# A change to a kernel

A Trainium2 kernel in Tile. Each change is traced through the code before it is run; then its result is given, and at the end why.

## The inputs

From the reference program:

~~~python
kernel_name = 'mk_xattn_ffn_d2_seqx_r8_b64c0d'
~~~

The reference program's inputs, by name, type and shape:

~~~text
x: float32 [16, 128, 256]
fside_S2_0: float32 [128]
ctx_2048: float32 [16, 128, 256]
L0_xattn_k: float32 [16, 256]
L0_ffn_W: float32 [256, 256]
L0_ffn_bias: float32 [256]
L0_ffn_rw1: float32 [64, 256]
L0_ffn_rb1: float32 [64]
L0_ffn_rw2: float32 [32, 64]
L0_ffn_rb2: float32 [32]
L0_ffn_A: float32 [16, 16, 256]
L0_ffn_B: float32 [16, 256, 16]
L0_ffn_gates: float32 [16]
L1_xattn_wq: float32 [256, 256]
L1_xattn_bq: float32 [256]
L1_xattn_wkv: float32 [512, 256]
L1_xattn_bkv: float32 [512]
L1_xattn_wp: float32 [256, 256]
L1_xattn_bp: float32 [256]
L1_ffn_router_w: float32 [32, 256]
L1_ffn_expert_bias: float32 [32]
L1_ffn_gate_w: float32 [32, 128, 256]
L1_ffn_up_w: float32 [32, 128, 256]
L1_ffn_down_w: float32 [32, 256, 128]
L1_ffn_shared_gate_w: float32 [128, 256]
L1_ffn_shared_up_w: float32 [128, 256]
L1_ffn_shared_down_w: float32 [256, 128]
~~~

## The kernel

This version passes the check below.

~~~python
from contextlib import ExitStack
import concourse.bass as bass
import concourse.tile as tile
from concourse import mybir
from concourse.masks import make_identity
from concourse._compat import with_exitstack
F32 = mybir.dt.float32
U32 = mybir.dt.uint32
I32 = mybir.dt.int32
ET = mybir.EngineType
AF = mybir.ActivationFunctionType
ALU = mybir.AluOpType
AX = mybir.AxisListType
P = 128
B = 16
S = 128
D = 256
NC2 = D // P
NH = 8
NF = S // NH
G = 4
NG = B // G
GT = G * S
E0, R0 = 16, 16
RH = 64
HEADS, DH = 16, 16
HW = 32
E1, TOPK, HID = 32, 4, 128
T = B * S
NDYN = T * TOPK // P - 1
NBLK = E1 + NDYN
RB = T // P
NRB = E1 * RB + 1
ZB = 4
XW = D + 2
NO_ROW = 2 * T * TOPK
EPS = 1e-5
ROUND = 12582912.0
RSQRT_BITS = float(0x5F3759DF)
@with_exitstack
def kernel_body(
    ctx: ExitStack,
    tc: tile.TileContext,
    x,
    ctxT,
    kpad,
    skip,
    rw1T,
    rb1,
    rw2T,
    rb2,
    gates,
    AT,
    WT,
    BT,
    bias0,
    wq,
    bq,
    wkvT,
    bk,
    bv,
    wp,
    bp,
    rwT,
    ebias,
    moe_w,
    out,
):
    nc = tc.nc
    V, A, PE, GP = nc.vector, nc.scalar, nc.tensor, nc.gpsimd
    keep = ctx.enter_context(tc.tile_pool(name="keep", bufs=1))
    psum = {}
    def open_psum(name, **banks):
        if psum:
            psum.pop("pool").__exit__(None, None, None)
        pool = tc.tile_pool(name=name, bufs=1, space=bass.MemoryType.PSUM, reuse_waits="tile")
        psum.update(pool=pool, tiles=pool.__enter__(), banks=banks)
    def bank(tag, name):
        return psum["tiles"].tile([P, 512], F32, tag=tag, name=name, bufs=psum["banks"][tag])
    def ps_a(name):
        return bank("a", name)
    def ps_b(name):
        return bank("b", name)
    def ps_c(name):
        return bank("c", name)
    open_psum("ps_conv", a=4, b=2, c=2)
    flip = [0]
    def evacuate(dst, src):
        flip[0] ^= 1
        if flip[0]:
            V.tensor_copy(dst, src)
        else:
            A.copy(dst, src)
    ident = keep.tile([P, P], F32, name="ident")
    make_identity(nc, ident)
    flipped = keep.tile([P, P], F32, name="flipped")
    GP.memset(flipped, 0.0)
    GP.affine_select(
        out=flipped, in_=flipped, compare_op=ALU.not_equal, fill=1.0,
        base=1 - P, pattern=[[1, P]], channel_multiplier=1,
    )
    minus_round = keep.tile([P, 1], F32, name="minus_round")
    GP.memset(minus_round, -ROUND)
    iota_u = keep.tile([P, E1], U32, name="iota_u")
    GP.iota(iota_u, pattern=[[1, E1]], base=0, channel_multiplier=0)
    iota_f = keep.tile([P, E1], F32, name="iota_f")
    V.tensor_copy(iota_f, iota_u)
    tri = keep.tile([P, P], F32, name="tri")
    GP.memset(tri, 1.0)
    GP.affine_select(
        out=tri, in_=tri, compare_op=ALU.is_gt, fill=0.0,
        base=0, pattern=[[1, P]], channel_multiplier=-1,
    )
    ones = keep.tile([P, P], F32, name="ones")
    GP.memset(ones, 1.0)
    upto = keep.tile([E1, 2, E1], F32, name="upto")
    GP.memset(upto, 1.0)
    GP.affine_select(
        out=upto[:, 0, :], in_=upto[:, 0, :], compare_op=ALU.is_ge, fill=0.0,
        base=0, pattern=[[1, E1]], channel_multiplier=-1,
    )
    V.tensor_copy(upto[:, 1, :], ident[:E1, :E1])
    row0 = keep.tile([P, E1], F32, name="row0")
    V.tensor_scalar(row0, iota_f, float(T), None, ALU.mult)
    full = keep.tile([P, RB - 1], F32, name="full")
    V.tensor_scalar(full, iota_f[:, 1:RB], float(P), None, ALU.mult)
    part_u = keep.tile([P, 1], U32, name="part_u")
    GP.iota(part_u, pattern=[[0, 1]], base=0, channel_multiplier=1)
    part_f = keep.tile([P, 1], F32, name="part_f")
    V.tensor_copy(part_f, part_u)
    def layernorm_stats(src, n, pool, name):
        mv = pool.tile([P, n, 2], F32, tag="ln_mv", name=f"mv_{name}")
        for j in range(n):
            st = pool.tile([P, 6], F32, tag="ln_st", name=f"st_{name}_{j}", bufs=4)
            V.bn_stats(st, src[:, j, :])
            V.bn_aggr(mv[:, j, :], st)
        hv = pool.tile([P, n], F32, tag="ln_hv", name=f"hv_{name}")
        V.tensor_scalar(hv, mv[:, :, 1], EPS, None, ALU.add)
        rs = pool.tile([P, n], F32, tag="ln_rs", name=f"rs_{name}")
        V.tensor_scalar(rs.bitcast(I32), hv.bitcast(I32), -0.5, RSQRT_BITS, ALU.mult, ALU.add)
        V.tensor_scalar(hv, hv, -0.5, None, ALU.mult)
        nb = pool.tile([P, n], F32, tag="ln_nb", name=f"nb_{name}")
        for _ in range(3):
            V.tensor_tensor(nb, rs, rs, ALU.mult)
            V.tensor_tensor(nb, nb, hv, ALU.mult)
            V.scalar_tensor_tensor(rs, nb, 1.5, rs, ALU.add, ALU.mult)
        V.scalar_tensor_tensor(nb, mv[:, :, 0], -1.0, rs, ALU.mult, ALU.mult)
        return rs, nb
    def normalize(dst, src, n, rs, nb):
        for j in range(n):
            A.activation(
                dst[:, j, :], src[:, j, :], AF.Identity, bias=nb[:, j : j + 1], scale=rs[:, j : j + 1]
            )
    def layernorm(dst, src, n, pool, name):
        rs, nb = layernorm_stats(src, n, pool, name)
        normalize(dst, src, n, rs, nb)
    def transpose_two(dst, src, j0, name, copy=None):
        pt = ps_b(f"pt_{name}_{j0}")
        ptv = pt.rearrange("p (j c s) -> p j c s", j=2, c=NC2)
        for j in range(2):
            for c in range(NC2):
                PE.transpose(ptv[:, j, c, :], src[:, j0 + j, c * P : (c + 1) * P], ident)
        (copy or evacuate)(dst[:, :, j0 : j0 + 2, :].rearrange("p c j s -> p j c s"), ptv)
    def transpose_pair(dst, src, name):
        for j0 in range(0, src.shape[1], 2):
            transpose_two(dst, src, j0, name)
    def quantize(dst, src, n, pool, name):
        am = pool.tile([P, n], F32, tag="q_am", name=f"am_{name}")
        V.tensor_reduce(am, src, AX.X, ALU.max, apply_absolute_value=True)
        sc = pool.tile([P, n], F32, tag="q_sc", name=f"sc_{name}")
        V.tensor_scalar(sc, am, 1.0 / 127.0, 1e-8, ALU.mult, ALU.max)
        rs = pool.tile([P, n], F32, tag="q_rs", name=f"rsc_{name}")
        V.reciprocal(rs, sc)
        for j in range(n):
            V.tensor_scalar(dst[:, j, :], src[:, j, :], rs[:, j : j + 1], ROUND, ALU.mult, ALU.add)
        return sc
    def unquantize(dst, n, sc):
        for j in range(n):
            V.tensor_scalar(
                dst[:, j, :], dst[:, j, :], ROUND, sc[:, j : j + 1], ALU.subtract, ALU.mult
            )
    xs_dram = tc.dram_tile([NRB * P, XW], F32, name="xs_dram")
    ys_dram = tc.dram_tile([T * TOPK, D], F32, name="ys_dram")
    x1 = [keep.tile([P, G, D], F32, name=f"x1_{g}") for g in range(NG)]
    rows_i = keep.tile([P, B, TOPK], I32, name="rows_i")
    hit = keep.tile([P, B, E1], F32, name="hit")
    before = keep.tile([P, B + 1, E1], F32, name="before")
    V.memset(before[:, 0, :], 0.0)
    result_u = keep.tile([P, B, TOPK], U32, name="result_u")
    GP.iota(result_u, pattern=[[P * TOPK, B], [1, TOPK]], base=0, channel_multiplier=TOPK)
    mid_pool = tc.tile_pool(name="mid", bufs=1)
    mid = mid_pool.__enter__()
    kTs = [mid.tile([P, NC2, 2, GT], F32, name=f"kT_{i}") for i in range(2)]
    vas = [mid.tile([P, G, HEADS, HW], F32, name=f"va_{i}") for i in range(2)]
    cT = mid.tile([P, NC2, B, S], F32, name="cT")
    cTf = cT.rearrange("p c b s -> p c (b s)")
    wkv_sb = mid.tile([P, NC2, 2 * D], F32, name="wkv_sb")
    bv_bc = mid.tile([P, D], F32, name="bv_bc")
    with tc.tile_pool(name="conv", bufs=1) as cp:
        xs = []
        for g in range(NG):
            t = cp.tile([P, G, D], F32, name=f"xs_{g}")
            nc.sync.dma_start(t, x[g * G : (g + 1) * G].rearrange("b s d -> s b d"))
            xs.append(t)
        HB = B // 2
        for hf in range(2):
            cols = slice(hf * HB * S, (hf + 1) * HB * S)
            A.dma_start(cTf[:, :, cols], ctxT[:, cols].rearrange("(c p) t -> p c t", p=P))
        tt = cp.tile([P, NF, D], F32, name="tt")
        row = kpad.shape[1]
        for f in range(0, NF, 2):
            tr = cp.tile([P, 2, D], F32, tag="tr", name=f"tr_{f}", bufs=3)
            nc.sync.dma_start(tr, bass.AP(kpad.tensor, f * row, [[1, P], [row, 2], [1, D]]))
            pt = ps_c(f"ptt_{f}")
            PE.matmul(pt, flipped, tr.rearrange("p f l -> p (f l)"), start=True, stop=True)
            evacuate(tt[:, f : f + 2, :].rearrange("p f l -> p (f l)"), pt)
        skip_bc = cp.tile([P, S], F32, name="skip_bc")
        A.dma_start(skip_bc, skip.partition_broadcast(P))
        def load(src, shape, name, pool=keep, eng=None):
            t = pool.tile(shape, F32, name=name)
            (eng or nc.sync).dma_start(t, src)
            return t
        chunked = "(c p) o -> p c o"
        nc.sync.dma_start(wkv_sb, wkvT.rearrange(chunked, p=P))
        bk_sb = load(bk, [P, NC2], "bk_sb")
        nc.sync.dma_start(bv_bc, bv.partition_broadcast(P))
        rw1_sb = load(rw1T.rearrange(chunked, p=P), [P, NC2, RH], "rw1_sb")
        rb1_sb = load(rb1, [RH, 1], "rb1_sb")
        rw2_sb = load(rw2T, [RH, E0], "rw2_sb")
        rb2_bc = load(rb2.partition_broadcast(P), [P, E0], "rb2_bc")
        gates_bc = load(gates.partition_broadcast(P), [P, E0], "gates_bc")
        at_sb = load(AT.rearrange(chunked, p=P), [P, NC2, E0 * R0], "at_sb")
        wt_sb = load(WT.rearrange(chunked, p=P), [P, NC2, D], "wt_sb")
        bt_sb = load(BT.rearrange(chunked, p=P), [P, NC2, D], "bt_sb")
        bias0_bc = load(bias0.partition_broadcast(P), [P, D], "bias0_bc")
        bq_sb = load(bq, [P, NC2], "bq_sb")
        bp_bc = load(bp.partition_broadcast(P), [P, D], "bp_bc")
        rw_sb = load(rwT.rearrange(chunked, p=P), [P, NC2, E1], "rw_sb")
        eb_bc = load(ebias.partition_broadcast(P), [P, E1], "eb_bc")
        rbg = keep.tile([P, E0], F32, name="rbg")
        GP.tensor_tensor(rbg, rb2_bc, gates_bc, ALU.add)
        odd = cp.tile([P, 1], U32, name="odd")
        V.tensor_scalar(odd, part_u, DH, None, ALU.bitwise_and)
        kq = keep.tile([P, 2], F32, name="kq")
        V.tensor_scalar(kq[:, 1:2], odd, 0.25 / DH, None, ALU.mult)
        V.tensor_scalar(kq[:, 0:1], kq[:, 1:2], -1.0, 0.25, ALU.mult, ALU.add)
        bkq = keep.tile([P, NC2, 2], F32, name="bkq")
        for i in range(2):
            V.tensor_scalar(bkq[:, :, i], bk_sb, kq[:, i : i + 1], None, ALU.mult)
        zero = cp.tile([P, 2 * XW], F32, name="zero")
        GP.memset(zero, 0.0)
        for e in range(E1):
            rows = xs_dram[e * T : e * T + ZB * P]
            nc.sync.dma_start(
                rows.rearrange("(m p n) d -> p m (n d)", p=P, n=2),
                zero.unsqueeze(1).to_broadcast([P, ZB // 2, 2 * XW]),
            )
        nc.sync.dma_start(xs_dram[E1 * T :], zero[:, :XW])
        vT = cp.tile([P, NC2, B, S], F32, name="vT")
        for g in range(NG):
            xn = cp.tile([P, G, D], F32, tag="xn1", name=f"xn1_{g}", bufs=2)
            layernorm(xn, xs[g], G, cp, f"a{g}")
            transpose_pair(vT[:, :, g * G : (g + 1) * G, :], xn, f"v{g}")
        oT = cp.tile([P, NC2, B, S], F32, name="oT")
        cube = [P, HB, NH, NH]
        for hf in range(2):
            bs = slice(hf * HB, (hf + 1) * HB)
            for f in range(NF):
                ch = slice(f * NH, (f + 1) * NH)
                kv = []
                for c in range(NC2):
                    t = cp.tile([P, 512], F32, tag=f"kv{c}", name=f"kv{c}_{hf}_{f}", bufs=3)
                    GP.tensor_tensor(
                        t.rearrange("p (b j i) -> p b j i", b=HB, j=NH),
                        vT[:, c, bs, ch].unsqueeze(2).to_broadcast(cube),
                        cT[:, c, bs, ch].unsqueeze(3).to_broadcast(cube),
                        ALU.mult,
                    )
                    kv.append(t)
                y = [ps_a(f"y{c}_{hf}_{f}") for c in range(NC2)]
                PE.matmul(y[0], tt[:, f, 0:P], kv[0], start=True, stop=True)
                PE.matmul(y[1], tt[:, f, P:D], kv[0], start=True, stop=False)
                PE.matmul(y[1], tt[:, f, 0:P], kv[1], start=False, stop=True)
                for c in range(NC2):
                    pr = cp.tile([P, 512], F32, tag="pr", name=f"pr{c}_{hf}_{f}", bufs=3)
                    prv = pr.rearrange("p (b j i) -> p b j i", b=HB, j=NH)
                    V.tensor_tensor(
                        prv,
                        y[c].rearrange("p (b j i) -> p b j i", b=HB, j=NH),
                        cT[:, c, bs, ch].unsqueeze(2).to_broadcast(cube),
                        ALU.mult,
                    )
                    V.tensor_reduce(oT[:, c, bs, ch], prv, AX.X, ALU.add)
            for c in range(NC2):
                flat = [P, HB, S]
                t1 = cp.tile(flat, F32, tag="sk1", name=f"sk1_{hf}_{c}", bufs=1)
                GP.tensor_tensor(t1, vT[:, c, bs, :], cT[:, c, bs, :], ALU.mult)
                GP.tensor_tensor(t1, t1, skip_bc.unsqueeze(1).to_broadcast(flat), ALU.mult)
                sk = cp.tile([P, HB * NF], F32, tag="sk", name=f"sk_{hf}_{c}", bufs=2)
                V.tensor_reduce(
                    sk, t1.rearrange("p b (f i) -> p (b f) i", i=NH), AX.X, ALU.add
                )
                t2 = cp.tile([P, HB * NF, NH], F32, tag="sk2", name=f"sk2_{hf}_{c}", bufs=1)
                GP.tensor_tensor(
                    t2,
                    cT[:, c, bs, :].rearrange("p b (f j) -> p (b f) j", j=NH),
                    sk.unsqueeze(2).to_broadcast([P, HB * NF, NH]),
                    ALU.mult,
                )
                ov = oT[:, c, bs, :].rearrange("p b (f j) -> p (b f) j", j=NH)
                GP.tensor_tensor(ov, ov, t2, ALU.add)
            for b0 in range(hf * HB, (hf + 1) * HB, 2):
                po = ps_b(f"po_{b0}")
                pov = po.rearrange("p (j c l) -> p j c l", j=2, c=NC2)
                for j in range(2):
                    for c in range(NC2):
                        PE.transpose(pov[:, j, c, :], oT[:, c, b0 + j, :], ident)
                g, j0 = divmod(b0, G)
                V.tensor_tensor(
                    x1[g][:, j0 : j0 + 2, :],
                    xs[g][:, j0 : j0 + 2, :],
                    po.rearrange("p (j d) -> p j d", j=2),
                    ALU.add,
                )
    sync_dep = mybir.DependencyInfo(mybir.DependencyClass.Sync, mybir.DependencyReason.DATA)
    scatters, results = [], []
    def apart(ins, group, done):
        tc.declare_no_dep(ins, group=group, reason="disjoint rows")
        tc.add_to_no_dep_group(group, ins)
        done.append(ins)
    def after(ins, done):
        for d in done:
            tc.add_manual_dep(ins, d.name, sync_dep, reason="rows of all")
    at_pool = tc.tile_pool(name="at", bufs=2, reuse_waits="tile")
    gw = at_pool.__enter__()
    rt_pool = tc.tile_pool(name="rt", bufs=2, side="right", reuse_waits="tile")
    rt = rt_pool.__enter__()
    for t in vas:
        GP.memset(t, 0.0)
        GP.memset(t[:, :, :, DH : DH + 1], 1.0)
    wsh = rt.tile([P, moe_w.shape[2]], F32, name="wsh", bufs=1)
    nc.sync.dma_start(wsh, moe_w[E1])
    acc = x1
    open_psum("ps_groups", s=3, b=2, v=1, c=2)
    def onehot(dst, idx, n, name):
        V.tensor_tensor(
            dst,
            iota_f[:, :n].unsqueeze(1).to_broadcast([P, G, n]),
            idx.unsqueeze(2).to_broadcast([P, G, n]),
            ALU.is_equal,
        )
    def top8(src, name, pool):
        n = src.shape[1]
        mx = pool.tile([P, n, 8], F32, tag="mx", name=f"mx_{name}")
        ix = pool.tile([P, n, 8], U32, tag="ix", name=f"ix_{name}")
        for j in range(n):
            V.max(mx[:, j, :], src[:, j, :])
            V.max_index(ix[:, j, :], mx[:, j, :], src[:, j, :])
        ixf = pool.tile([P, n, 8], F32, tag="ixf", name=f"ixf_{name}")
        V.tensor_copy(ixf, ix)
        return mx, ixf
    wdT = {nm: keep.tile([P, NC2, NC2, P], F32, name=f"{nm}_dT") for nm in ("wq", "wp")}
    wqdT, wpdT = [wdT[nm].rearrange("p c o s -> p c (o s)") for nm in ("wq", "wp")]
    def quantized_weights():
        for i, (nm, src) in enumerate((("wq", wq), ("wp", wp))):
            w = rt.tile([P, NC2, D], F32, tag=f"gu{i}", name=f"{nm}_sb", bufs=1)
            nc.sync.dma_start(w, src.rearrange("(c p) o -> p c o", p=P))
            wd = rt.tile([P, NC2, D], F32, tag="pick", name=f"{nm}_d", bufs=1)
            yield
            sc = quantize(wd, w, NC2, gw, nm)
            yield
            unquantize(wd, NC2, sc)
            yield
            yield
            transpose_pair(wdT[nm], wd, nm)
            yield
    def keys_values(t4):
        cols = slice(t4 * GT, (t4 + 1) * GT)
        for o in range(NC2):
            pk = ps_c(f"pk_{t4}_{o}")
            for c in range(NC2):
                PE.matmul(
                    pk, wkv_sb[:, c, o * P : (o + 1) * P], cTf[:, c, cols],
                    start=(c == 0), stop=(c == NC2 - 1),
                )
            V.tensor_scalar(
                kTs[t4 % 2][:, o, 0, :], pk, kq[:, 0:1], bkq[:, o, 0:1], ALU.mult, ALU.add
            )
            A.activation(
                kTs[t4 % 2][:, o, 1, :], pk, AF.Identity, bias=bkq[:, o, 1:2], scale=kq[:, 1:2]
            )
            yield
        for b in range(t4 * G, (t4 + 1) * G):
            pv = ps_c(f"pv_{b}")
            for c in range(NC2):
                PE.matmul(
                    pv[:, :D], cT[:, c, b, :], wkv_sb[:, c, D : 2 * D],
                    start=(c == 0), stop=(c == NC2 - 1),
                )
            V.tensor_tensor(
                vas[t4 % 2][:, b % G, :, 0:DH],
                pv[:, :D].rearrange("p (h d) -> p h d", d=DH),
                bv_bc.rearrange("p (h d) -> p h d", d=DH),
                ALU.add,
            )
            yield
    def prepare(g):
        xn = gw.tile([P, G, D], F32, tag="xn", name=f"xn2_{g}")
        rs, nb = layernorm_stats(x1[g], G, gw, f"b{g}")
        yield
        normalize(xn, x1[g], G, rs, nb)
        GP.tensor_tensor(x1[g], x1[g], bias0_bc.unsqueeze(1).to_broadcast([P, G, D]), ALU.add)
        yield
        xT = gw.tile([P, NC2, G, S], F32, tag="xT", name=f"xT2_{g}")
        yield
        for j0 in range(0, G, 2):
            transpose_two(xT, xn, j0, f"f{g}", A.copy)
            yield
        xTf = xT.rearrange("p c j s -> p c (j s)")
        ph = ps_c(f"ph_{g}")
        for c in range(NC2):
            PE.matmul(ph[:RH, :], rw1_sb[:, c, :], xTf[:, c, :], start=(c == 0), stop=(c == NC2 - 1))
        hT = gw.tile([RH, GT], F32, tag="hT", name=f"hT_{g}")
        A.activation(hT, ph[:RH, :], AF.Silu, bias=rb1_sb)
        yield
        yield
        pl = ps_c(f"pl_{g}")
        plv = pl[:, : G * E0].rearrange("p (j e) -> p j e", j=G)
        for j in range(G):
            PE.matmul(plv[:, j, :], hT[:, j * S : (j + 1) * S], rw2_sb, start=True, stop=True)
        small = [P, G, E0]
        lg = gw.tile(small, F32, tag="lg0", name=f"lg0_{g}")
        V.tensor_tensor(lg, plv, rbg.unsqueeze(1).to_broadcast(small), ALU.add)
        yield
        mx, ixf = top8(lg, f"r{g}", gw)
        yield
        df = gw.tile([P, G], F32, tag="df", name=f"df_{g}")
        V.tensor_tensor(df, mx[:, :, 1], mx[:, :, 0], ALU.subtract)
        e2 = gw.tile([P, G], F32, tag="e2", name=f"e2_{g}")
        A.activation(e2, df, AF.Exp)
        yield
        c1 = gw.tile([P, G], F32, tag="c1", name=f"c1_{g}")
        V.tensor_scalar(c1, e2, 1.0, None, ALU.add)
        V.reciprocal(c1, c1)
        c2 = gw.tile([P, G], F32, tag="c2", name=f"c2_{g}")
        V.tensor_tensor(c2, e2, c1, ALU.mult)
        co = gw.tile(small, F32, tag="co", name=f"co_{g}")
        oh = gw.tile(small, F32, tag="oh0", name=f"oh0_{g}")
        onehot(co, ixf[:, :, 0], E0, "co")
        V.tensor_tensor(co, co, c1.unsqueeze(2).to_broadcast(small), ALU.mult)
        onehot(oh, ixf[:, :, 1], E0, "oh")
        V.tensor_tensor(oh, oh, c2.unsqueeze(2).to_broadcast(small), ALU.mult)
        V.tensor_tensor(co, co, oh, ALU.add)
        wxs = {}
        for j0 in range(0, G, 2):
            pa = ps_c(f"pa_{g}_{j0}")
            pav = pa.rearrange("p (j e r) -> p j e r", j=2, e=E0)
            for j in range(2):
                for c in range(NC2):
                    PE.matmul(
                        pa[:, j * D : (j + 1) * D], xT[:, c, j0 + j, :], at_sb[:, c, :],
                        start=(c == 0), stop=(c == NC2 - 1),
                    )
            wx = gw.tile([P, 2, E0, R0], F32, tag="wx", name=f"wx_{g}_{j0}")
            V.tensor_tensor(
                wx, pav, co[:, j0 : j0 + 2, :].unsqueeze(3).to_broadcast([P, 2, E0, R0]), ALU.mult
            )
            wxs[j0] = wx
            yield
        yield
        for j0 in range(0, G, 2):
            wxT = gw.tile([P, NC2, 2, S], F32, tag="wxT", name=f"wxT_{g}_{j0}")
            transpose_two(wxT, wxs[j0].rearrange("p j e r -> p j (e r)"), 0, f"w{g}_{j0}", A.copy)
            yield
            pf = ps_c(f"pf_{g}_{j0}")
            for j in range(2):
                o = pf[:, j * D : (j + 1) * D]
                for c in range(NC2):
                    PE.matmul(o, xT[:, c, j0 + j, :], wt_sb[:, c, :], start=(c == 0), stop=False)
                for c in range(NC2):
                    PE.matmul(o, wxT[:, c, j, :], bt_sb[:, c, :], start=False, stop=(c == NC2 - 1))
            V.tensor_tensor(
                x1[g][:, j0 : j0 + 2, :], x1[g][:, j0 : j0 + 2, :],
                pf.rearrange("p (j d) -> p j d", j=2), ALU.add,
            )
            yield
        xn = gw.tile([P, G, D], F32, tag="xn", name=f"xn3_{g}")
        rs, nb = layernorm_stats(x1[g], G, gw, f"c{g}")
        yield
        normalize(xn, x1[g], G, rs, nb)
        GP.tensor_tensor(x1[g], x1[g], bp_bc.unsqueeze(1).to_broadcast([P, G, D]), ALU.add)
        yield
        yield
        sc = quantize(xn, xn, G, gw, f"x{g}")
        yield
        unquantize(xn, G, sc)
        yield
        yield
        xT = gw.tile([P, NC2, G, S], F32, tag="xT", name=f"xT3_{g}")
        for j0 in range(0, G, 2):
            transpose_two(xT, xn, j0, f"q{g}", A.copy)
            yield
        yield
        qT = gw.tile([P, NC2, GT], F32, tag="qT", name=f"qT_{g}", bufs=3)
        for o in range(NC2):
            pq = ps_c(f"pq_{g}_{o}")
            for c in range(NC2):
                PE.matmul(
                    pq, wqdT[:, c, o * P : (o + 1) * P], xT[:, c].rearrange("p j s -> p (j s)"),
                    start=(c == 0), stop=(c == NC2 - 1),
                )
            A.activation(qT[:, o, :], pq, AF.Identity, bias=bq_sb[:, o : o + 1])
        ready[g] = qT
        yield
    ready = {}
    def attention():
        n_steps = 4 * B
        exs, pts, eTs, pvs, ods, scs = {}, {}, {}, {}, {}, {}
        ss = {}
        for n in range(n_steps + 8):
            if n < n_steps:
                b, r = divmod(n, 4)
                g, j = divmod(b, G)
                if r % 2 == 0:
                    seq = slice(j * S, (j + 1) * S)
                    for i in range(2):
                        ss[n + i] = bank("s", f"s_{n + i}")
                    for c in range(NC2):
                        for i in range(2):
                            rows = slice((r + i) * HW, (r + i + 1) * HW)
                            PE.matmul(
                                ss[n + i][:, c * 2 * S : (c + 1) * 2 * S].rearrange("p (h m) -> p h m", h=2),
                                ready[g][rows, c, seq], kTs[g % 2][rows, c, :, seq],
                                start=True, stop=True, tile_position=((r + i) * HW, 0),
                            )
                sc = ss.pop(n)
                scv = sc.rearrange("p (a m) -> p a m", a=4)
                nm = gw.tile([P, 4], F32, tag="nm", name=f"nm_{n}", bufs=4)
                V.tensor_reduce(nm, scv, AX.X, ALU.max)
                ex = gw.tile([P, 4, S], F32, tag="ex", name=f"ex_{n}", bufs=4)
                V.tensor_tensor(
                    ex, scv, nm.unsqueeze(2).to_broadcast([P, 4, S]), ALU.subtract
                )
                A.activation(ex, ex, AF.Exp)
                exs[n] = ex
            m = n - 2
            if 0 <= m < n_steps:
                ex = exs.pop(m)
                pt = ps_b(f"pe_{m}")
                for a in range(4):
                    PE.transpose(pt[:, a * S : (a + 1) * S], ex[:, a, :], ident)
                eT = gw.tile([P, 4, S], F32, tag="eT", name=f"eT_{m}", bufs=3)
                A.copy(eT.rearrange("p a n -> p (a n)"), pt)
                eTs[m] = eT
            m = n - 3
            if 0 <= m < n_steps:
                b, r = divmod(m, 4)
                if r == 0:
                    pvs[b] = bank("v", f"pav_{b}")
                eT = eTs.pop(m)
                g, j = divmod(b, G)
                for a in range(4):
                    PE.matmul(
                        pvs[b][a * HW : (a + 1) * HW, r * S : (r + 1) * S],
                        vas[g % 2][:, j, a // 2 * NH + r * 2 + a % 2, :], eT[:, a, :], start=True, stop=True,
                        tile_position=(0, a * HW),
                    )
                if r == 3:
                    oh = gw.tile([P, 4, S], F32, tag="oh", name=f"oh_{b}", bufs=1)
                    A.copy(oh.rearrange("p r n -> p (r n)"), pvs.pop(b))
                    ods[b] = oh
            m = n - 4
            if 0 <= m < n_steps and m % 4 == 3:
                b = m // 4
                oh = ods.pop(b)
                po = ps_c(f"po_{b}")
                for r in range(4):
                    PE.transpose(po[:, r * S : (r + 1) * S], oh[:, r, :], ident)
                pov = po.rearrange("p (h d) -> p h d", d=HW)
                rd = gw.tile([P, HEADS], F32, tag="rd", name=f"rd_{b}")
                V.reciprocal(rd, pov[:, :, DH])
                ob = gw.tile([P, 1, D], F32, tag="ob", name=f"ob_{b}")
                V.tensor_tensor(
                    ob.rearrange("p one (h d) -> p (one h) d", d=DH), pov[:, :, 0:DH],
                    rd.unsqueeze(2).to_broadcast([P, HEADS, DH]), ALU.mult,
                )
                ods[b] = gw.tile([P, 1, D], F32, tag="od", name=f"od_{b}")
                scs[b] = quantize(ods[b], ob, 1, gw, f"o{b}")
            m = n - 6
            if 0 <= m < n_steps and m % 4 == 3:
                b = m // 4
                od = ods.pop(b)
                pt = ps_b(f"pot_{b}")
                for c in range(NC2):
                    PE.transpose(pt[:, c * P : (c + 1) * P], od[:, 0, c * P : (c + 1) * P], ident)
                oTb = gw.tile([P, NC2, S], F32, tag="oTb", name=f"oTb_{b}")
                A.activation(
                    oTb.rearrange("p c n -> p (c n)"), pt[:, :D], AF.Identity, bias=minus_round
                )
                ods[b] = oTb
            m = n - 7
            if 0 <= m < n_steps and m % 4 == 3:
                b = m // 4
                g, j = divmod(b, G)
                oTb = ods.pop(b)
                pp = ps_c(f"pp_{b}")
                for c in range(NC2):
                    PE.matmul(
                        pp[:, :D], oTb[:, c, :], wpdT[:, c, :], start=(c == 0), stop=(c == NC2 - 1)
                    )
                V.scalar_tensor_tensor(
                    acc[g][:, j, :], pp[:, :D], scs.pop(b), acc[g][:, j, :], ALU.mult, ALU.add
                )
            yield
    xT4s = {}
    def route(b0, n):
        g, j0 = divmod(b0, G)
        src = acc[g][:, j0 : j0 + n, :]
        m = 2 if b0 == B - 4 else G
        xe = rt.tile([P, m, TOPK, XW], F32, tag=f"xe{m}", name=f"xe_{b0}", bufs=1)[:, :n]
        rs, nb = layernorm_stats(src, n, rt, f"d{b0}")
        yield
        normalize(xe[:, :, 0, :D], src, n, rs, nb)
        yield
        for j in range(n):
            A.copy(xe[:, j, 1:, :D], xe[:, j, 0:1, :D].to_broadcast([P, TOPK - 1, D]))
        GP.tensor_copy(xe[:, :, :, D].bitcast(U32), result_u[:, b0 : b0 + n, :])
        yield
        if j0 == 0:
            xT4s[g] = rt.tile([P, NC2, G, S], F32, tag="xT4", name=f"xT4_{g}")
        xT4 = xT4s[g][:, :, j0 : j0 + n, :]
        for j in range(0, n, 2):
            transpose_two(xT4, xe[:, :, 0, :D], j, f"m{b0}", A.copy)
            yield
        yield
        pl = ps_c(f"pr_{b0}")
        plv = pl[:, : n * E1].rearrange("p (j e) -> p j e", j=n)
        for j in range(n):
            for c in range(NC2):
                PE.matmul(
                    plv[:, j, :], xT4[:, c, j, :], rw_sb[:, c, :],
                    start=(c == 0), stop=(c == NC2 - 1),
                )
        shape = [P, n, E1]
        def tmp(name):
            return rt.tile(shape, F32, tag=name, name=f"{name}_{b0}", bufs=1)
        z = tmp("z")
        yield
        V.tensor_copy(z, plv)
        yield
        e = tmp("e")
        A.activation(e, z, AF.Abs)
        A.activation(e, e, AF.Exp, scale=-1.0)
        yield
        u = tmp("u")
        V.tensor_scalar(u, e, 1.0, None, ALU.add)
        yield
        ln = tmp("ln")
        A.activation(ln, u, AF.Ln)
        V.tensor_scalar(u, u, 1.0, None, ALU.subtract)
        one = tmp("one")
        V.tensor_scalar(one, u, 0.0, None, ALU.is_equal)
        V.tensor_tensor(u, u, one, ALU.add)
        V.reciprocal(u, u)
        yield
        V.tensor_tensor(ln, ln, u, ALU.mult)
        V.tensor_tensor(ln, ln, one, ALU.add)
        V.tensor_tensor(ln, ln, e, ALU.mult)
        V.scalar_tensor_tensor(z, z, 0.0, ln, ALU.max, ALU.add)
        sco = tmp("sco")
        yield
        A.activation(sco, z, AF.Sqrt)
        yield
        bsc = tmp("bsc")
        V.tensor_tensor(bsc, sco, eb_bc.unsqueeze(1).to_broadcast(shape), ALU.add)
        _, ixf = top8(bsc, f"m{b0}", rt)
        yield
        four = [P, n, TOPK, E1]
        oh = rt.tile(four, F32, tag="oh4", name=f"oh4_{b0}", bufs=1)
        V.tensor_tensor(
            oh, iota_f.unsqueeze(1).unsqueeze(1).to_broadcast(four),
            ixf[:, :, :TOPK].unsqueeze(3).to_broadcast(four), ALU.is_equal,
        )
        tiles = slice(b0, b0 + n)
        V.tensor_reduce(hit[:, tiles, :], oh.rearrange("p j k e -> p j e k"), AX.X, ALU.add)
        for j in range(b0, b0 + n):
            V.tensor_tensor(before[:, j + 1, :], before[:, j, :], hit[:, j, :], ALU.add)
        yield
        pr = ps_c(f"prank_{b0}")
        prv = pr[:, : n * E1]
        PE.matmul(prv, tri, hit[:, tiles, :].rearrange("p j e -> p (j e)"), start=True, stop=False)
        PE.matmul(prv, ones, before[:, tiles, :].rearrange("p j e -> p (j e)"), start=False, stop=True)
        pick = rt.tile(four, F32, tag="pick", name=f"pick_{b0}", bufs=1)
        V.tensor_tensor(pick, oh, sco.unsqueeze(2).to_broadcast(four), ALU.mult)
        share = rt.tile([P, n, TOPK], F32, tag="share", name=f"share_{b0}")
        V.tensor_reduce(share, pick, AX.X, ALU.add)
        sm = rt.tile([P, n], F32, tag="sm", name=f"sm_{b0}")
        V.tensor_reduce(sm, share, AX.X, ALU.add)
        V.tensor_scalar(sm, sm, 1e-20, None, ALU.add)
        V.reciprocal(sm, sm)
        V.tensor_tensor(
            xe[:, :, :, D + 1], share, sm.unsqueeze(2).to_broadcast([P, n, TOPK]), ALU.mult
        )
        row = tmp("row")
        V.tensor_tensor(
            row, prv.rearrange("p (j e) -> p j e", j=n),
            row0.unsqueeze(1).to_broadcast(shape), ALU.add,
        )
        V.tensor_tensor(pick, oh, row.unsqueeze(2).to_broadcast(four), ALU.mult)
        rows_f = rt.tile([P, n, TOPK], F32, tag="rows_f", name=f"rows_f_{b0}")
        V.tensor_reduce(rows_f, pick, AX.X, ALU.add)
        V.tensor_copy(rows_i[:, tiles, :], rows_f)
        for j in range(n):
            for k in range(TOPK):
                d = GP.indirect_dma_start(
                    out=xs_dram, in_=xe[:, j, k, :], in_offset=None,
                    out_offset=bass.IndirectOffsetOnAxis(ap=rows_i[:, b0 + j, k : k + 1], axis=0),
                )
                apart(d.ins, "scatter", scatters)
        yield
    up0 = NC2 * 2 * HID
    def shared_expert(g):
        xT4 = xT4s.pop(g)
        wgu = wsh[:, :up0].rearrange("p (c w i) -> p c w i", c=NC2, w=2)
        xTf = xT4.rearrange("p c j s -> p c (j s)")
        gu = []
        for w in range(2):
            pgu = ps_c(f"pg{w}_{g}")
            for c in range(NC2):
                PE.matmul(pgu, wgu[:, c, w, :], xTf[:, c, :], start=(c == 0), stop=(c == NC2 - 1))
            t = rt.tile([P, GT], F32, tag=f"gu{w}", name=f"gus{w}_{g}", bufs=1)
            V.tensor_scalar(t, pgu, 7.0, -7.0, ALU.min, ALU.max)
            gu.append(t)
            yield
        gc, uc = gu
        A.activation(gc, gc, AF.Silu)
        V.tensor_tensor(uc, gc, uc, ALU.mult)
        yield
        for j0 in range(0, G, 2):
            pd = ps_c(f"pd_{g}_{j0}")
            for j in range(2):
                PE.matmul(
                    pd[:, j * D : (j + 1) * D],
                    uc[:, (j0 + j) * S : (j0 + j + 1) * S], wsh[:, up0 : up0 + D],
                    start=True, stop=True,
                )
            V.tensor_tensor(
                acc[g][:, j0 : j0 + 2, :], acc[g][:, j0 : j0 + 2, :],
                pd.rearrange("p (j d) -> p j d", j=2), ALU.add,
            )
            yield
    left = keep.tile([P, NBLK], F32, name="left")
    table = keep.tile([1, 2, P], I32, name="table")
    none = keep.tile([P, NBLK], I32, name="none")
    bits = keep.tile([P, NBLK], I32, name="bits")
    def block_table():
        pn = ps_c("pn")
        PE.matmul(pn[:E1, 0:1], before[:, B, :], ones[:, 0:1], start=True, stop=True)
        n = rt.tile([E1, 1], F32, name="n_e", bufs=1)
        yield
        V.tensor_copy(n, pn[:E1, 0:1])
        own = rt.tile([E1, E1], F32, name="own", bufs=1)
        V.tensor_scalar(own, ident[:E1, :E1], n, None, ALU.mult)
        pw = bank("v", "pw")
        PE.matmul(pw[:, :E1], ones[:E1, :], own, start=True, stop=True)
        yield
        V.tensor_copy(left[:, :E1], pw[:, :E1])
        over = rt.tile([E1, RB - 1], F32, name="over", bufs=1)
        V.tensor_scalar(over, full[:E1, :], n, None, ALU.is_lt)
        more = rt.tile([E1, 1], F32, name="more", bufs=1)
        V.tensor_reduce(more, over, AX.X, ALU.add)
        more_bc = rt.tile([E1, P], F32, name="more_bc", bufs=1)
        V.tensor_copy(more_bc, more.to_broadcast([E1, P]))
        pc = ps_c("pc")
        PE.matmul(pc[:, : 2 * E1], more_bc, upto.rearrange("p a e -> p (a e)"), start=True, stop=True)
        yield
        cm = rt.tile([P, 2, E1], F32, name="cm", bufs=1)
        V.tensor_copy(cm.rearrange("p a e -> p (a e)"), pc[:, : 2 * E1])
        past = rt.tile([P, E1], F32, name="past", bufs=1)
        V.tensor_scalar(past, cm[:, 0, :], part_f, None, ALU.is_le)
        er = rt.tile([P, 2], F32, name="er", bufs=1)
        V.tensor_reduce(er[:, 0:1], past, AX.X, ALU.add)
        V.tensor_tensor(past, past, cm[:, 1, :], ALU.mult)
        off = rt.tile([P, 1], F32, name="off", bufs=1)
        V.tensor_reduce(off, past, AX.X, ALU.add)
        V.scalar_tensor_tensor(off, off, -1.0, part_f, ALU.mult, ALU.add)
        V.tensor_scalar(off, off, 1.0, None, ALU.add)
        V.scalar_tensor_tensor(er[:, 1:2], er[:, 0:1], float(RB), off, ALU.mult, ALU.add)
        V.tensor_scalar(er[:, 1:2], er[:, 1:2], float(E1 * RB), None, ALU.min)
        of = rt.tile([P, E1], F32, name="of", bufs=1)
        V.tensor_scalar(of, iota_f, er[:, 0:1], None, ALU.is_equal)
        V.tensor_tensor(of, of, left[:, :E1], ALU.mult)
        rest = rt.tile([P, 1], F32, name="rest", bufs=1)
        V.tensor_reduce(rest, of, AX.X, ALU.add)
        V.scalar_tensor_tensor(rest, off, -float(P), rest, ALU.mult, ALU.add)
        more_own = rt.tile([NDYN, NDYN], F32, name="more_own", bufs=1)
        V.tensor_scalar(more_own, ident[:NDYN, :NDYN], rest[:NDYN, :], None, ALU.mult)
        PE.matmul(pw[:, E1:NBLK], ones[:NDYN, :], more_own, start=True, stop=True)
        yield
        V.tensor_copy(left[:, E1:NBLK], pw[:, E1:NBLK])
        V.tensor_scalar(er[:, 0:1], er[:, 0:1], float(E1 - 1), None, ALU.min)
        pe = ps_c("per")
        for i in range(2):
            PE.matmul(pe[0:1, i * P : (i + 1) * P], er[:, i : i + 1], ident, start=True, stop=True)
        yield
        V.tensor_copy(table.rearrange("p a q -> p (a q)"), pe[0:1, : 2 * P])
        free = rt.tile([P, NBLK], F32, name="free", bufs=1)
        V.tensor_scalar(free, left, part_f, None, ALU.is_le)
        V.tensor_scalar(none, free, float(NO_ROW), None, ALU.mult)
        V.tensor_scalar(bits, free, 1.0, None, ALU.subtract)
        yield
    xs_blocks = xs_dram.rearrange("(n p) d -> n p d", p=P)
    def load_rows(b, rb):
        xb = yp.tile([P, XW], F32, tag="xb", name=f"xb_{b}", bufs=14)
        ld = nc.sync.dma_start(xb, xs_blocks[rb].rearrange("n p d -> (n p) d"))
        after(ld.ins, scatters)
        return xb
    def turn(b, xb):
        pt = ps_b(f"xbt_{b}")
        for c in range(NC2):
            PE.transpose(pt[:, c * P : (c + 1) * P], xb[:, c * P : (c + 1) * P], ident)
        xbT = yp.tile([P, NC2, P], F32, tag="xbT", name=f"xbT_{b}", bufs=4)
        evacuate(xbT.rearrange("p c n -> p (c n)"), pt[:, :D])
        return xbT
    def hidden(b, xbT, w):
        pgu = ps_a(f"pgu_{b}")
        if b < E1:
            for i in range(2):
                for c in range(NC2):
                    PE.matmul(
                        pgu[:, i * P : (i + 1) * P], w((c * 2 + i) * HID, HID), xbT[:, c, :],
                        start=(c == 0), stop=(c == NC2 - 1),
                    )
        else:
            for c in range(NC2):
                PE.matmul(
                    pgu[:, : 2 * P], xbT[:, c, :], w(c * 2 * HID, 2 * HID),
                    start=(c == 0), stop=(c == NC2 - 1),
                )
        gu = yp.tile([P, 2, P], F32, tag="gu", name=f"gu_{b}", bufs=3)
        V.tensor_scalar(
            gu.rearrange("p w n -> p (w n)"), pgu[:, : 2 * P], 7.0, -7.0, ALU.min, ALU.max
        )
        A.activation(gu[:, 0, :], gu[:, 0, :], AF.Silu)
        hb = yp.tile([P, P], F32, tag="hb", name=f"hb_{b}", bufs=5)
        V.tensor_tensor(hb, gu[:, 0, :], gu[:, 1, :], ALU.mult)
        return hb
    def turn_hidden(b, hr):
        pt = ps_b(f"hbt_{b}")
        PE.transpose(pt[:, :P], hr, ident)
        hb = yp.tile([P, P], F32, tag="hbT", name=f"hbT_{b}", bufs=3)
        evacuate(hb, pt[:, :P])
        return hb
    def down(b, xb, hb, w):
        pd = ps_c(f"pdb_{b}")
        PE.matmul(pd[:, :D], hb, w(up0, D), start=True, stop=True)
        yb = yp.tile([P, D], F32, tag="yb", name=f"yb_{b}", bufs=16)
        A.activation(yb, pd[:, :D], AF.Copy, scale=xb[:, D + 1 : D + 2])
        ri = yp.tile([P, 1], I32, tag="ri", name=f"ri_{b}", bufs=16)
        V.tensor_scalar(
            ri, xb[:, D : D + 1].bitcast(I32), bits[:, b : b + 1], none[:, b : b + 1],
            ALU.bitwise_and, ALU.bitwise_or,
        )
        d = GP.indirect_dma_start(
            out=ys_dram, in_=yb, in_offset=None,
            out_offset=bass.IndirectOffsetOnAxis(ap=ri, axis=0),
            bounds_check=T * TOPK - 1, oob_is_err=False,
        )
        apart(d.ins, "results", results)
    def combine(g):
        for j in range(g * G, (g + 1) * G):
            yg = yp.tile([P, TOPK * D], F32, tag="yg", name=f"yg_{j}", bufs=6)
            eng = nc.sync if j % 2 else nc.scalar
            ld = eng.dma_start(
                yg, ys_dram[j * P * TOPK : (j + 1) * P * TOPK].rearrange("(p k) d -> p (k d)", p=P)
            )
            after(ld.ins, results)
            E = GP if j % 3 == 2 else V
            E.tensor_tensor(yg[:, : 2 * D], yg[:, : 2 * D], yg[:, 2 * D :], ALU.add)
            E.tensor_tensor(yg[:, :D], yg[:, :D], yg[:, D : 2 * D], ALU.add)
            E.tensor_tensor(acc[g][:, j % G, :], acc[g][:, j % G, :], yg[:, :D], ALU.add)
            if j % 2:
                nc.sync.dma_start(
                    out[j - 1 : j + 1].rearrange("b s d -> s b d"), acc[g][:, j % G - 1 : j % G + 1, :]
                )
    def chain(*stages):
        for stage in stages:
            yield from stage
    def turns(*stages):
        stages = list(stages)
        while stages:
            stages = [st for st in stages if next(st, stages) is not stages]
    def later(stage, n):
        for _ in range(n):
            yield
        yield from stage
    turns(prepare(0), later(prepare(1), 4), later(keys_values(0), 8), later(quantized_weights(), 8))
    attend = attention()
    behind = ahead = iter(())
    for g in range(NG):
        ahead = chain(
            ahead,
            keys_values(g + 1) if g + 1 < NG else (),
            prepare(g + 2) if g + 2 < NG else (),
        )
        for r in range(16):
            next(attend)
            if g and r == 7:
                behind = chain(behind, route((g - 1) * G, G), *([shared_expert(g - 1)] if g - 1 < 2 else []))
            for _ in range(2 if g + 1 < NG else 4):
                next(ahead, None)
                next(behind, None)
    turns(ahead)
    behind = chain(behind, route(B - 4, 2))
    turns(attend, behind, behind, behind)
    at_pool.__exit__(None, None, None)
    mid_pool.__exit__(None, None, None)
    wt_pool = ctx.enter_context(tc.tile_pool(name="wt", bufs=1, reuse_waits="tile"))
    wts = wt_pool.tile([P, E1, moe_w.shape[2]], F32, name="wts")
    EARLY = 12
    for e in range(EARLY):
        nc.sync.dma_start(wts[:, e, :], moe_w[e])
    turns(route(B - 2, 2))
    turns(block_table(), chain(shared_expert(NG - 2), shared_expert(NG - 1)))
    rt_pool.__exit__(None, None, None)
    open_psum("ps_blocks", a=4, b=2, c=2)
    yp = ctx.enter_context(tc.tile_pool(name="yp", bufs=1, reuse_waits="tile"))
    def own_weights(e):
        return lambda at, n: wts[:, e, at : at + n]
    def further_weights(q):
        e = nc.values_load(
            table[0:1, 0, q : q + 1], engines=[ET.PE], min_val=0, max_val=E1 - 1,
            skip_runtime_bounds_check_because="a count of experts",
        )
        return lambda at, n: wts[:, bass.ds(e, 1), at : at + n].rearrange("p o n -> p (o n)")
    def row_block(q):
        rb = nc.values_load(
            table[0:1, 1, q : q + 1], engines=[ET.SP], min_val=0, max_val=NRB - 1,
            skip_runtime_bounds_check_because="a block of the table",
        )
        return bass.ds(rb, 1)
    LEAD, TURN, LAG = 8, 2, 3
    xbs, xbTs, hbs, ws = {}, {}, {}, {}
    for i in range(-LEAD, NBLK + LAG):
        if 0 <= i < E1 - EARLY:
            A.dma_start(wts[:, EARLY + i, :], moe_w[EARLY + i])
        b = i + LEAD
        if b < NBLK:
            xbs[b] = load_rows(b, slice(b * RB, b * RB + 1) if b < E1 else row_block(b - E1))
        b = i + TURN
        if 0 <= b < NBLK:
            xbTs[b] = turn(b, xbs[b])
        if 0 <= i < NBLK:
            ws[i] = own_weights(i) if i < E1 else further_weights(i - E1)
            hbs[i] = hidden(i, xbTs.pop(i), ws[i])
        b = i - LAG + 1
        if E1 <= b < NBLK:
            hbs[b] = turn_hidden(b, hbs[b])
        b = i - LAG
        if 0 <= b < NBLK:
            down(b, xbs.pop(b), hbs.pop(b), ws.pop(b))
    for g in range(NG):
        combine(g)
    psum.pop("pool").__exit__(None, None, None)
def _inputs(i):
    import numpy as np
    def a(name):
        return np.asarray(i[name])
    k = a("L0_xattn_k")
    kpad = np.zeros((NF, P - 1 + D), k.dtype)
    kpad[:, P - 1 :] = k
    gu = np.stack([a("L1_ffn_gate_w"), a("L1_ffn_up_w")], 1)
    gus = np.stack([a("L1_ffn_shared_gate_w"), a("L1_ffn_shared_up_w")], 0)[None]
    gu = np.concatenate([gu, gus], 0)
    gu = gu.reshape(E1 + 1, 2, HID, NC2, P).transpose(0, 4, 3, 1, 2).reshape(E1 + 1, P, -1)
    dn = np.concatenate([a("L1_ffn_down_w"), a("L1_ffn_shared_down_w")[None]], 0)
    moe_w = np.concatenate([gu, dn.transpose(0, 2, 1)], 2)
    wkv, bkv = a("L1_xattn_wkv"), a("L1_xattn_bkv")
    def columns(v):
        return v.reshape(NC2, P).T
    return {
        "x": a("x"),
        "ctxT": a("ctx_2048").transpose(2, 0, 1).reshape(D, B * S),
        "kpad": kpad,
        "skip": a("fside_S2_0").reshape(1, S),
        "rw1T": a("L0_ffn_rw1").T,
        "rb1": a("L0_ffn_rb1").reshape(RH, 1),
        "rw2T": a("L0_ffn_rw2")[:E0].T,
        "rb2": a("L0_ffn_rb2")[:E0].reshape(1, E0),
        "gates": a("L0_ffn_gates").reshape(1, E0),
        "AT": a("L0_ffn_A").reshape(E0 * R0, D).T,
        "WT": a("L0_ffn_W").T,
        "BT": a("L0_ffn_B").transpose(0, 2, 1).reshape(E0 * R0, D),
        "bias0": a("L0_ffn_bias").reshape(1, D),
        "wq": a("L1_xattn_wq"),
        "bq": columns(a("L1_xattn_bq")),
        "wkvT": wkv.T,
        "bk": columns(bkv[:D]),
        "bv": bkv[D:].reshape(1, D),
        "wp": a("L1_xattn_wp").reshape(D, NC2, 4, 2, DH).transpose(0, 2, 1, 3, 4).reshape(D, D),
        "bp": a("L1_xattn_bp").reshape(1, D),
        "rwT": a("L1_ffn_router_w").T,
        "ebias": a("L1_ffn_expert_bias").reshape(1, E1),
        "moe_w": moe_w,
    }
def kernel(**inputs):
    import numpy as _np
    import concourse.bacc as _bacc
    import concourse.tile as _tile
    from concourse import mybir as _mybir
    from concourse.bass_utils import run_bass_kernel_spmd as _run
    nc = _bacc.Bacc("TRN2", target_bir_lowering=False, num_devices=1)
    arrays, args = {}, []
    for name, v in _inputs(inputs).items():
        v = _np.ascontiguousarray(v)
        arrays[f"in_{name}_dram"] = v
        args.append(
            nc.dram_tensor(f"in_{name}_dram", v.shape, _mybir.dt.from_np(v.dtype), kind="ExternalInput").ap()
        )
    args.append(nc.dram_tensor("out_0_dram", (B, S, D), F32, kind="ExternalOutput").ap())
    with _tile.TileContext(nc) as tc:
        kernel_body(tc, *args)
    r = _run(nc, [arrays], core_ids=[0])
    return r.results[0]["out_0_dram"]
~~~

## The check

Each version is built for the chip and then run in the instruction-level simulator with its race detector on. The run must end, and the outputs must be finite and agree with the reference within bounds. A version can fail by a data race, a semaphore race, a deadlock, NaN or inf, wrong values, a read of memory that it has not written, or a refusal by the build. The simulator fills memory that was never written with NaN and refuses most reads of bytes that still belong to an earlier tile. Tile gives a tile its slot at its first write; tiles of one tag take their slots in the order in which the code first writes them, while other ready work may be reordered; a deadlock over slots is found when the kernel is built.

## Change 1, to the kernel above

~~~diff
--- before.py
+++ after.py
@@ -1,4 +1,4 @@
-from contextlib import ExitStack
+from contextlib import ExitStack, nullcontext
 import concourse.bass as bass
 import concourse.tile as tile
 from concourse import mybir
@@ -536,7 +536,9 @@
                 sc = ss.pop(n)
                 scv = sc.rearrange("p (a m) -> p a m", a=4)
                 nm = gw.tile([P, 4], F32, tag="nm", name=f"nm_{n}", bufs=4)
-                V.tensor_reduce(nm, scv, AX.X, ALU.max)
+                mx = V.tensor_reduce(nm, scv, AX.X, ALU.max)
+                for _ in range(1 if n < n_steps - 16 else 2):
+                    pace(mx.ins)
                 ex = gw.tile([P, 4, S], F32, tag="ex", name=f"ex_{n}", bufs=4)
                 V.tensor_tensor(
                     ex, scv, nm.unsqueeze(2).to_broadcast([P, 4, S]), ALU.subtract
@@ -613,6 +615,18 @@
                 )
             yield
     xT4s = {}
+    waiting = []
+    def scatter():
+        xe, b, j, k = waiting.pop(0)
+        d = GP.indirect_dma_start(
+            out=xs_dram, in_=xe[:, j, k, :], in_offset=None,
+            out_offset=bass.IndirectOffsetOnAxis(ap=rows_i[:, b, k : k + 1], axis=0),
+        )
+        apart(d.ins, "scatter", scatters)
+        return d.ins
+    def pace(ins):
+        if waiting:
+            tc.add_manual_dep(scatter(), ins.name, sync_dep, reason="one by one")
     def route(b0, n):
         g, j0 = divmod(b0, G)
         src = acc[g][:, j0 : j0 + n, :]
@@ -710,13 +724,10 @@
         rows_f = rt.tile([P, n, TOPK], F32, tag="rows_f", name=f"rows_f_{b0}")
         V.tensor_reduce(rows_f, pick, AX.X, ALU.add)
         V.tensor_copy(rows_i[:, tiles, :], rows_f)
-        for j in range(n):
-            for k in range(TOPK):
-                d = GP.indirect_dma_start(
-                    out=xs_dram, in_=xe[:, j, k, :], in_offset=None,
-                    out_offset=bass.IndirectOffsetOnAxis(ap=rows_i[:, b0 + j, k : k + 1], axis=0),
-                )
-                apart(d.ins, "scatter", scatters)
+        waiting.extend((xe, b0 + j, j, k) for j in range(n) for k in range(TOPK))
+        if g + 1 == NG:
+            while waiting:
+                scatter()
         yield
     up0 = NC2 * 2 * HID
     def shared_expert(g):
@@ -896,6 +907,7 @@
         yield from stage
     turns(prepare(0), later(prepare(1), 4), later(keys_values(0), 8), later(quantized_weights(), 8))
     attend = attention()
+    HURRY = 0
     behind = ahead = iter(())
     for g in range(NG):
         ahead = chain(
@@ -904,7 +916,8 @@
             prepare(g + 2) if g + 2 < NG else (),
         )
         for r in range(16):
-            next(attend)
+            with tc.high_priority(HURRY) if g + 1 == NG else nullcontext():
+                next(attend)
             if g and r == 7:
                 behind = chain(behind, route((g - 1) * G, G), *([shared_expert(g - 1)] if g - 1 < 2 else []))
             for _ in range(2 if g + 1 < NG else 4):
@@ -912,7 +925,13 @@
                 next(behind, None)
     turns(ahead)
     behind = chain(behind, route(B - 4, 2))
-    turns(attend, behind, behind, behind)
+    def hurried():
+        while True:
+            with tc.high_priority(HURRY):
+                if next(attend, turns) is turns:
+                    return
+            yield
+    turns(hurried(), behind, behind, behind)
     at_pool.__exit__(None, None, None)
     mid_pool.__exit__(None, None, None)
     wt_pool = ctx.enter_context(tc.tile_pool(name="wt", bufs=1, reuse_waits="tile"))
~~~

### Trace

**Step 1. The diff, hunk by hunk.**
- Import: adds `nullcontext`.
- `attention()`: keeps the instruction of `V.tensor_reduce(nm, scv, ...)` as `mx`, then calls `pace(mx.ins)` once for n < 48 and twice for n of 48 to 63. Touches tags `nm`, `s` and `ex`, and through `pace` the `xe4` tiles, `rows_i` and `xs_dram`.
- New `waiting`, `scatter()` and `pace()`: one indirect DMA per pop, with a Sync dependency on the reduce.
- `route`: 4n scatters are queued instead of issued. They are flushed only if g == 3.
- - `HURRY = 0`, `high_priority(0)` around attention for g == 3, and `hurried()` in place of `attend` in its `turns`.

**Step 2. Names and operands.** `pace`, `waiting` and `scatter` are bound in `kernel_body` after `def attention` but before `attend` is first advanced, so the closure resolves. `mx` in `attention` is local and clashes with nothing there. The DMA has the same operands as the removed one: `rows_i[:, b, k:k+1]` with b = b0 + j, and `xe[:, j, k, :]`. `rows_i` is in `keep`, has one column per b and k, and is written by `V.tensor_copy(rows_i[:, tiles, :], rows_f)` before the extend. These operands hold.

**Step 3. Is every scatter issued before `load_rows`?** `after(ld.ins, scatters)` needs the complete list. Route(8,4) comes before route(12,2) in `behind`, and route(12,2) has g = 3, so `while waiting: scatter()` drains whatever remains. Route(14,2) drains its own. The list holds 256 entries before the first `load_rows`.

**Step 4. When does the first batch enter `waiting`?** The yields of `route` with n = 4 are: stats 1, normalize 2, copies 3, transposes 4 and 5, bare 6, matmul and `z` 7, copy 8, Exp 9, `u` 10, reciprocal 11, `sco` 12, Sqrt 13, top8 14, `before` 15, rows 16. The extend runs in the 16th `next`.

Attention step n equals 16g + r. Route(0,4) joins `behind` at g = 1, r = 7, with two `next` calls per r. Calls 1 and 2 fall at r = 7, and calls 15 and 16 at r = 14. The extend therefore follows attention step n = 30, with 16 entries.

**Step 5. When are they popped?** One pop per step while n < 48: the first at n = 31, the ninth at n = 39, the sixteenth at n = 46. The scatter popped at 46 reads `xe_0[:, 3, 3, :]` and may not run before the reduce `mx` of n = 46.

**Step 6. When is the next `xe4` tile written?** Route(4,4) joins at g = 2, r = 7, which is n = 39. By then `behind` is empty: `shared_expert(0)` has five yields, used from g = 1, r = 15 to the start of g = 2. The second `next` at r = 7 runs `normalize(xe[:, :, 0, :D], ...)`, the first write of `xe_4`. Its tag is `xe4` (m = G because b0 is not 12) with `bufs=1`. `xe_0` still has seven readers to come in the code, popped at n = 40 to 46.

The slot goes free only after every accessor of `xe_0`. So the first write of `xe_4` waits for the scatter of n = 46, hence for `mx` of n = 46.

In the old code all sixteen readers of `xe_0` were issued inside route(0,4), so that wait looked backwards only. Here it looks forward by seven attention steps.

**Step 7. Is a forward wait harmless?** It could be, since other ready work may be scheduled ahead of a stalled write. The question is whether reaching `mx` of n = 46 needs anything that stands behind `xe_4`.

Route(4,4) makes its fourth `next` at r = 8, after attention step n = 40. There `transpose_two(xT4, xe[:, :, 0, :D], 0, ...)` takes `ps_b("pt_m4_0")`, tag `b`, two banks. Its first write is a PE transpose reading `xe_4`, so it waits for `normalize`.

At n = 41, attention takes `pt = ps_b("pe_39")`, since m = n − 2. It has the same tag `b` and comes later in the code. Tiles of one tag are first written in code order, so `pe_39` waits for `pt_m4_0`.

**Step 8. Does `mx` of n = 46 need `pe_39`?**
- `mx` of 46 reads bank `s_46`. Tag `s` has three banks, so `s_46` needs the slot of `s_43`.
- `s_43` is freed after its last reader, the subtract that writes `ex_43`.
- Tag `ex` has `bufs=4`, so `ex_43` needs the slot of `ex_39`.
- `ex_39` is freed after its four transposes into `pe_39`: `PE.transpose(pt[:, a * S : (a + 1) * S], ex[:, a, :], ident)`.

The circle closes: `pe_39` → `pt_m4_0` → `xe_4` normalize → release of `xe_0` → scatter of n = 46 → `mx` of 46 → `s_46` → release of `s_43` → `ex_43` → release of `ex_39` → `pe_39`.

**Step 9. Could the margin be off by one?** If the last pop came one step earlier, `mx` of 45 would be the target: `s_45` needs `s_42`, `ex_42` needs `ex_38`, and `pe_38` is written at n = 40, before `pt_m4_0`. The margin is thus a single step on this path, so the counts matter.

Pops: the entries are 4 × 4 = 16 and `range(1 if n < n_steps - 16 else 2)` gives one each for n = 31 to 46, as 31 + 15 = 46. The extend cannot have been seen at n = 30, because `next(attend)` precedes the `behind` calls in each r.

Transposes: yield 3 follows the `GP.tensor_copy`, so call 4 contains the first transpose. Calls 3 and 4 fall at r = 8, after n = 40, and `pe_39` follows at n = 41. The counts stand.

The second transpose of route(4,4), `pt_m4_2` at call 5, r = 9, falls after n = 41; the first alone suffices.

**Step 10. Remaining places.** `route(8,4)` is queued at g = 3, where steps pop two at a time; `xe_8` is written around n = 55 or later, while route(4,4)'s batch, queued after n = 46, drains from n = 47: one pop, then two each, ending at n = 55. Order with `xe_8` is close but comes later than the circle above. `high_priority(0)` changes no data dependency; its scheduler effect is not printed. The scatters write disjoint rows, as before. Each pop adds a Vector to GpSimd edge only, with no new shared semaphore written by hand.

**Step 11. Weighing.** Operands, completeness of `scatters` and names hold. The dependency circle over `xe4`, `b`, `s` and `ex` arises on every schedule that keeps first writes of a tag in code order, and it is met while slots are assigned in the build. The forecast is a deadlock over slots, before anything runs.

Verdict before the run: it deadlocks (chance of passing: 7 in 100).

### Result

The version deadlocked.

~~~text
DeadlockException: Deadlock detected!
Tile xe_4_3142 (needed by I-3205, InstTensorCopy from kernel.py::641) is waiting for a slot of tag 'xe4' of pool 'rt' (bufs=1); all of that tag's slots are held by xe_0_2382.
Tile ex_43_3290 (needed by I-3291, InstTensorTensor from kernel.py::543) is waiting for a slot of tag 'ex' of pool 'at' (bufs=4); all of that tag's slots are held by ex_39_3110, ex_40_3187, ex_41_3218, ex_42_3254.
Tile s_46_3403 (needed by I-3405, InstMatmult from kernel.py::531) is waiting for a slot of tag 's' of pool 'ps_groups' (bufs=3); all of that tag's slots are held by s_43_3244, s_44_3327, s_45_3328.
If the tiles on a line above must be live at the same time, raise bufs= for their tag or give some of them another tag.
  line 1040, in kernel: with _tile.TileContext(nc) as tc:
~~~

## Trying a fix

Step 8 found this circle: `xe_4` waits for `xe_0`, `ex_43` for `ex_39`, `s_46` for `s_43`, as printed. The single-pop range spreads sixteen scatters over n = 31 to 46. Two pops per step finish at n = 38, before route(4,4), without another `xe4` buffer.

~~~diff
--- before.py
+++ after.py
@@ -538,5 +538,5 @@
                 nm = gw.tile([P, 4], F32, tag="nm", name=f"nm_{n}", bufs=4)
                 mx = V.tensor_reduce(nm, scv, AX.X, ALU.max)
-                for _ in range(1 if n < n_steps - 16 else 2):
+                for _ in range(2):
                     pace(mx.ins)
                 ex = gw.tile([P, 4, S], F32, tag="ex", name=f"ex_{n}", bufs=4)
~~~

The first batch leaves at n = 31 to 38 and the second at n = 47 to 54, ahead of the next `xe4` writers at n = 39 and 55. The third loses ten entries by n = 63, and route(12,2) flushes six before route(14,2) takes `xe4`. Every slot wait then looks backwards and no space is added. The remaining risk is a fault hidden by the deadlock, such as one in the paced dependencies. Chance of passing: 88 in 100.

The patched version passed the check.

The pass confirms that two pops per step remove the deadlock, though the patched version was not run on a chip. It cures the fault for the check, and every scatter that change 1 paced still waits for a reduce, though two now share one. It gives up the one-by-one spread of the first two batches before n = 48. A second `xe4` buffer, 16,512 bytes a partition more, would be another place to mend only if that much space were freed elsewhere; it is untested. The run does not show how few steps with two pops would suffice.

## Why change 1 failed

The check's text gives the deciding rule: Tile gives a slot at a tile's first write, and tiles of one tag are first written in code order. A slot wait is harmless when every access to the old tile stands in the code before the next tile's first write and depends, through data or slots, only on code before that write. A dependency on a later loop step can break that. Before the change, `route` issued all its scatters itself and without an edge to attention, so this wait could not reach forward. The link through tag `b` follows from that rule and the code, and is not in the message.

On a chip. The build stops while the instructions are being ordered, so no program exists and nothing reaches a chip.

The trace in hindsight. The forecast before the first run was right, and Steps 7 and 8 decided it. Recounted, these hold: the extend after n = 30, pops at 31 to 46, `pt_m4_0` after n = 40 and `pe_39` at n = 41.

Step 3 is false in "The list holds 256 entries": three batches of 16 and two of 8 give 64. Its conclusion about completeness survives.

Step 6 calls `normalize` "the first write of `xe_4`". It is first in the code, but the message has the slot requested by I-3205, an InstTensorCopy, likely `GP.tensor_copy(xe[:, :, :, D].bitcast(U32), ...)`. The wait on `xe_0` is the same.

The result settles the `s`, `ex` and `xe4` links of Step 8. Step 9's claim about one pop earlier stays untested, since the patched version ends the first batch eight steps earlier, at n = 38. Step 10 left the scheduler effect of `high_priority(0)` open; the patched version passed with it in place.

To carry over. When a change makes an access to a tile wait for a later loop step, find the tile that takes its slot next and trace whether the later step needs, through data or through other tags' slots and their first-write order, anything that waits for that next tile.
